# A change to a kernel

A Trainium2 kernel in raw Bass for eight cores. Each change is traced through the code before it is run; then its result is given, and at the end why.

## The inputs

The reference program's inputs, by name, type and shape, before any split over the cores:

~~~text
x: float32 [8, 1024, 128]
adj: int32 [1024, 1024]
L0_gnn_Wq: float32 [128, 128]
L0_gnn_bq: float32 [128]
L0_gnn_Wk: float32 [128, 128]
L0_gnn_bk: float32 [128]
L0_gnn_Wv: float32 [128, 128]
L0_gnn_bv: float32 [128]
L0_gnn_Wo: float32 [128, 128]
L0_gnn_bo: float32 [128]
L0_gnn_gamma: float32 [128]
L0_gnn_beta: float32 [128]
L1_gnn_W: float32 [128, 128]
L1_gnn_a: float32 [256, 1]
L2_gnn_wq: float32 [128, 128]
L2_gnn_bq: float32 [128]
L2_gnn_wk: float32 [128, 128]
L2_gnn_bk: float32 [128]
L2_gnn_wv: float32 [128, 128]
L2_gnn_bv: float32 [128]
L2_gnn_wo: float32 [128, 128]
L2_gnn_bo: float32 [128]
L3_gnn_W: float32 [8, 128, 16]
L3_gnn_a_src: float32 [8, 16]
L3_gnn_a_dst: float32 [8, 16]
L3_gnn_beta_tilde: float32 []
L3_gnn_W_out: float32 [128, 128]
~~~

## The kernel

This version passes the check below. Parts that the changes do not touch are left out, as marked.

~~~python
from contextlib import ExitStack
import numpy as np
import concourse.bass as bass
from concourse import mybir
F32 = mybir.dt.float32
F32R = mybir.dt.float32r
BF16 = mybir.dt.bfloat16
I32 = mybir.dt.int32
ACT = mybir.ActivationFunctionType
ALU = mybir.AluOpType
AX = mybir.AxisListType
P = 128
B, N, D = 8, 1024, 128
T = N // P
HALF = 512
NH = N // HALF
H0, DH0 = 4, 32
H3, DH3 = 8, 16
SLOT3 = 32
SCALE = 1.0 / float(np.sqrt(DH0))
E_HI, E_LO = float(np.exp(10.0)), float(np.exp(-10.0))
BIG = 1e38
FLOOR = -1e30
ALPHA = 0.2
PRIOR_EPS = 1e-6
LN_EPS = 1e-5
EXP_AND_LN = 6
RING = 6
UNITS0 = 2 * NH * T
CHUNKS0 = NH * T
CAPPED = range(7, 28, 4)
O0_AT = 24
PREPARE_AT = 3
MASK_AHEAD = 3
EDGES_AT = 4
EDGES_EARLY = 3
UNITS2 = T * H0
EARLY_HEADS = 1
WARM = 4
COPY_LAG, T_LAG, VALUES_LAG = 2, 1, 1
PT_RING = 8
CHUNKS3 = H3 * T // 4
REFILL = 3
SHARED = (3, 5, 9, 12)
G0_DONE = 13
FACTORS_SPREAD = (2, 3, 0, 1, 7, 4, 5, 6)
ROW_TILE = 32
FACTORS_KEPT = (3, 7, 2, 6)
def by_gpsimd(n):
    return (2, 3) if n in SHARED else (3,)
POOL_ORDER = [(n, k) for n in range(CHUNKS3) for k in by_gpsimd(n)]
VECTOR_ORDER = [(0, 2), (1, 2), (0, 0), (0, 1), (1, 0), (1, 1)]
# ... lines 53 to 57 left out
def tiles_until(order, n):
    return 1 + max(at for at, (m, _) in enumerate(order) if m <= n)
WQ, WK, WV, WO = 0, 1, 2, 3
WOUT3 = 8
MATRICES = ["L0_gnn_Wq", "L0_gnn_Wk", "L0_gnn_Wv", "L0_gnn_Wo", "L2_gnn_wq", "L2_gnn_wk", "L2_gnn_wv",
            "L2_gnn_wo", "L3_gnn_W_out"]
COLS = ["L0_gnn_bq", "L0_gnn_bk", "L2_gnn_bq", "L2_gnn_bk"]
ROWS = ["L0_gnn_bv", "L0_gnn_bo", "L0_gnn_gamma", "L0_gnn_beta", "L2_gnn_bv", "L2_gnn_bo",
        "L1_gnn_a", "L3_gnn_a_src", "L3_gnn_a_dst"]
SQUARE = len(MATRICES)
BV0, BO0, GAMMA, BETA, BV2, BO2, A1, _, A3_SRC, A3_DST = range(10)
SIGNALS = (
# ... lines 70 to 86 left out
    def __init__(self, eng, sem):
        self.eng, self.sem, self.n = eng, sem, 0
    def __call__(self, ins):
        self.n += 1
        ins.then_inc(self.sem, 1)
        self.eng.wait_ge(self.sem, self.n)
def blocks(ap):
    return ap.rearrange("p (t d) -> p t d", d=P)
def spread(ap, n):
    return ap.unsqueeze(2).broadcast_to((ap.shape[0], ap.shape[1], n))
def repeat(ap, n):
    return ap.unsqueeze(1).broadcast_to((ap.shape[0], n, ap.shape[1]))
def build(nc, a, out):
    with ExitStack() as ctx:
        def sb(name, shape, dt=F32):
            return ctx.enter_context(nc.sbuf_tensor(name, shape, dt))
        def sem(name):
            return ctx.enter_context(nc.semaphore(name))
# ... lines 105 to 115 left out
        ident = sb("ident", [P, P])
# ... lines 117 to 122 left out
        pick_q = sb("pick_q", [P, H0, 6, DH0], F32R)
        amax = sb("amax", [P, 8])
        xin = sb("xin", [P, N])
        xs = sb("xs", [P, N])
        hn = sb("hn", [P, N])
# ... lines 128 to 135 left out
        empty_row = mask_free[0:1, N:2 * N]
        scratch = pair[:, 1, :]
        cn3 = hn[:]
        v3 = sb("v3", [P, T, H3, SLOT3])
        bnst = sb("bnst", [P, T, 6])
        mv = sb("mv", [P, T, 2])
        veps, lnv, isd, nwt, rstd = (sb(n, [P, T]) for n in ("veps", "lnv", "isd", "nwt", "rstd"))
        dmax1 = sb("dmax1", [P, 2])
        small1 = sb("small1", [P, 4, T])
        small2 = sb("small2", [P, 3, UNITS2])
        dm1, c1, d1, rz1 = (small1[:, i, :] for i in range(4))
        v1 = pair[:].rearrange("p a (t c) -> p (a t) c", c=256)
        tiles1 = [ring[:, i, :] for i in range(RING)] + [xin[:], vn[:]]
# ... lines 149 to 158 left out
        with nc.sbuf_tensor("kq0", [P, 2, N], F32) as kq0:
            k0T, q0T = kq0[:, 0, :], kq0[:, 1, :]
        with (nc.sbuf_tensor("parts", [P, 4, N], F32R) as parts,
              nc.sbuf_tensor("stacks", [P, 2 * H0, N], F32R) as stacks):
# ... lines 163 to 167 left out
        psum = ctx.enter_context(nc.psum_tensor("psum", [P, 3, N], F32))
        acc = ctx.enter_context(nc.psum_tensor("acc", [P, NH, HALF], F32))
        def slot0(u):
            return (u if u < O0_AT else u + 1) % 3
        slot = [psum[:, i, :] for i in range(3)]
        def cap(u):
            return pair[:, 0, CAPPED.index(u) % 2 * HALF:(CAPPED.index(u) % 2 + 1) * HALF]
        def stack_at(i, h, of_q):
            return slot[(2 + 2 * h + of_q) % 3][:, i * HALF:(i + 1) * HALF]
        def stacked(i, h):
            return i * H0 + h + 1
        def tile3(n, k):
            if k in by_gpsimd(n):
                return pool_ring3[POOL_ORDER.index((n, k)) % len(pool_ring3)]
            return ring3[VECTOR_ORDER.index((n, k)) % len(ring3)]
# ... lines 183 to 189 left out
        S = {name: sem(name) for name in SIGNALS.split()}
# ... lines 191 to 194 left out
        def _(sp):
            for i in range(NH):
                cs = slice(i * HALF, (i + 1) * HALF)
                sp.dma_start(xin[:, cs], a["x"][:, cs]).then_inc(S[f"x_in{i}"], 16)
            sp.wait_ge(S["x_in1"], 16)
            for c in range(T):
                sp.dma_start(edge[:, c, :].bitcast(I32), a["adjT"][c * P:(c + 1) * P, :]).then_inc(adjT_in[c], 16)
            sp.dma_start(wT[:, 4:SQUARE, :], a["matrices"][:, 4:SQUARE, :]).then_inc(S["weights_in"], 16)
            sp.dma_start(w1[:, 0:P], a["L1_gnn_W"]).then_inc(S["weights_in"], 16)
            sp.dma_start(w3[:, 0:P], a["L3_gnn_W"]).then_inc(S["weights_in"], 16)
            sp.dma_start(beta3[:, 0:1], a["L3_gnn_beta_tilde"].broadcast_to((P, 1))).then_inc(S["weights_in"], 16)
            for c in range(T):
                if c >= 2:
                    sp.wait_ge(S["maskN_ready"], c - 1)
                sp.dma_start(adj_stage[:, c % 2, :].bitcast(I32),
                             a["adj"][c * P:(c + 1) * P, :]).then_inc(adj_in[c % 2], 16)
            for i in range(NH):
                cs = slice(i * HALF, (i + 1) * HALF)
                sp.wait_ge(S["x_done"], i + 1)
                sp.dma_start(out[:, cs], xs[:, cs]).then_inc(S["x_stored"], 16)
            sp.wait_ge(S["x_stored"], NH * 16)
        n_weights = 16 * 4
        @block.gpsimd
        def _(pool):
            pool.memset(ident[:], 0.0).then_inc(S["pool_link"], 1)
            pool.wait_ge(S["pool_link"], 1)
            pool.affine_select(out=ident[:], in_=ident[:], compare_op=ALU.not_equal, fill=1.0, base=0,
                               pattern=[[-1, P]], channel_multiplier=1).then_inc(S["pool_link"], 1)
            pool.memset(ones[:], 1.0)
            pool.memset(onesB[:], 1.0)
            pool.memset(pick_k[:].bitcast(F32), 0.0)
            pool.memset(pick_q[:].bitcast(F32), 0.0).then_inc(S["pool_link"], 1)
            pool.wait_ge(S["pool_link"], 3)
            pool.tensor_copy(identB[:], ident[:])
            for picked, at in ((pick_k, 1), (pick_k, 3), (pick_q, 2), (pick_q, 3)):
                last = pool.tensor_copy(picked[:, :, at, :], ident[:].rearrange("p (h f) -> p h f", h=H0))
            last.then_inc(S["consts"], 1)
            pool.wait_ge(S["hT_psum"], 2)
            pool.tensor_scalar(hn[:], hn[:], 0.0, None, ALU.max).then_inc(S["pool_link"], 1)
            pool.wait_ge(S["pool_link"], 4)
            pool.wait_ge(S["rows_in"], 16)
            pool.tensor_tensor(blocks(hn[:]), blocks(hn[:]), repeat(rows[:, BO0, :], T), ALU.add)
            pool.tensor_tensor(blocks(xin[:]), blocks(xin[:]), repeat(rows[:, BETA, :], T),
                               ALU.add).then_inc(S["biased"], 1)
            def upper_bound(u):
                half, c = u // 2 // T, u // 2 % T
                if half == 0:
                    pool.wait_ge(S["mask0_ready"], c + 1)
                if CAPPED.index(u) >= 2:
                    pool.wait_ge(S["p0_ready"], CAPPED[CAPPED.index(u) - 2] + 1)
                pool.tensor_scalar(cap(u), maskB[:, c, half * HALF:(half + 1) * HALF], E_HI, E_LO, ALU.add,
                                   ALU.max).then_inc(S["cap_ready"], 1)
            for m in range(CHUNKS0):
                for u in (2 * m + 4, 2 * m + 5):
                    if u in CAPPED:
                        upper_bound(u)
                if m % T and m < CHUNKS0 - 1:
                    half = slice(m // T * HALF, (m // T + 1) * HALF)
                    pool.wait_ge(S["ctx0_read"], m + 1)
                    if m % T > 1:
                        pool.wait_ge(S["ctx0_added"], m - m // T - 1)
                    pool.tensor_tensor(ctx0[:, half], ctx0[:, half], part0[:, m % 2, :],
                                       ALU.add).then_inc(S["ctx0_added"], 1)
            pool.wait_ge(S["s0_ready"], UNITS0)
            for c in range(T):
                if c == 1:
                    pool.wait_ge(S["h_ready"], 6)
                pool.wait_ge(adj_in[c % 2], 16 * (c // 2 + 1))
                pool.tensor_scalar(maskB[:, c, :], adj_stage[:, c % 2, :].bitcast(I32), 0.0, -BIG, ALU.is_equal,
                                   ALU.mult).then_inc(S["maskN_ready"], 1)
            pool.wait_ge(S["maskN_ready"], T)
            pool.memset(v3[:], 0.0).then_inc(S["v3_zero"], 1)
            pool.wait_ge(S["h_ready"], 6)
            pool.tensor_tensor(blocks(xs[:]), blocks(xs[:]), repeat(rows[:, BO2, :], T),
                               ALU.add).then_inc(S["biased"], 1)
            for c in range(T):
                pool.wait_ge(S["g_ready"], c + 1)
                pool.tensor_tensor(edge[:, c, :], edge[:, c, :], mask1[:, c, :], ALU.mult).then_inc(S["edge_ready"], 1)
            pool.wait_ge(S["edge_ready"], T)
            for n in range(CHUNKS3):
                for k in by_gpsimd(n):
                    tile = tile3(n, k)
                    pool.wait_ge(S["t3_ready"], POOL_ORDER.index((n, k)) + 1)
                    pool.tensor_tensor(tile, tile, edge[:, n % T, :], ALU.mult).then_inc(S["p3_pool"], 1)
        @block.tensor
        def _(pe):
            mm = nc.tensor.matmul
            def transpose_blocks(dst, src):
                for t in range(T):
                    last = nc.tensor.transpose(dst[:, t * P:(t + 1) * P], src[:, t * P:(t + 1) * P], ident[:])
                return last
            def transpose_half(dst, src, i):
                for t in range(i * T // 2, (i + 1) * T // 2):
                    last = nc.tensor.transpose(dst[:, t * P:(t + 1) * P], src[:, t * P:(t + 1) * P], ident[:])
                return last
            def keep_clock(dst, products):
                for _ in range(products):
                    mm(dst, ident[:], ident[:], start=True, stop=True)
            def h_transposed(layer, i, dst):
                pe.wait_ge(S["h_ready"], 2 * layer + i + 1)
                transpose_half(dst, hx, i).then_inc(S["hT_psum"], 1)
            def project_T(layer, dst, w, i):
                pe.wait_ge(S["hT_ready"], 2 * layer + i + 1)
                return mm(dst[:, i * HALF:(i + 1) * HALF], w, hT[:, i * HALF:(i + 1) * HALF],
                          start=True, stop=True)
            def project_rows(dst, lhs, w, i):
                for t in range(i * T // 2, (i + 1) * T // 2):
                    last = mm(dst[:, t * P:(t + 1) * P], lhs[:, t * P:(t + 1) * P], w, start=True, stop=True)
                return last
            def project_values(k):
                for i in range(2):
                    last = project_rows(acc[:].rearrange("p i c -> p (i c)"), hT, wT[:, 4 * k + WV, :], i)
                last.then_inc(S["v_psum"], 1)
# ... lines 308 to 321 left out
            def first_projections():
                values = acc[:].rearrange("p i c -> p (i c)")
                h_transposed(0, 0, slot[2])
                pe.wait_ge(S["weights0_in"], 2 * 16)
                for i in range(NH):
                    project_T(0, slot[0], wT[:, WK, :], i).then_inc(S["k_psum"], 1)
                    project_T(0, slot[1], wT[:, WQ, :], i).then_inc(S["q_psum"], 1)
                    if i == 0:
                        h_transposed(0, 1, slot[2])
                    last = project_rows(values, hT, wT[:, WV, :], i)
                last.then_inc(S["v_psum"], 1)
            def queries_keys():
                for i in range(NH):
                    h_transposed(2, i, slot[2])
                    if i == 1:
                        stack_heads(0, range(EARLY_HEADS, H0))
                    project_T(2, slot[0], wT[:, 4 + WK, :], i).then_inc(S["k_psum"], 1)
                    project_T(2, slot[1], wT[:, 4 + WQ, :], i).then_inc(S["q_psum"], 1)
                    if i == 0:
                        keep_clock(slot[2][:, HALF:HALF + P], WARM)
                        stack_heads(0, range(EARLY_HEADS))
                project_values(1)
                stack_heads(1)
            def layer0():
                def scores(n):
                    half, c = n // T, n % T
                    cols_q = slice(half * HALF, (half + 1) * HALF)
                    if 2 * n == O0_AT + 2:
                        pe.wait_ge(S["o0_read"], 1)
                    if n >= 1:
                        pe.wait_ge(S["e0_done"], 2 * n if 2 * n == O0_AT else 2 * n - 1)
                    dst = [slot[slot0(2 * n + h // 2)][:, h % 2 * HALF:(h % 2 + 1) * HALF] for h in range(H0)]
                    for h in range(H0):
                        hs = slice(h * DH0, (h + 1) * DH0)
                        last = mm(dst[h], k0T[hs, c * P:(c + 1) * P], q0T[hs, cols_q],
                                  start=True, stop=2 * n + h // 2 in CAPPED)
                    if half == 0:
                        pe.wait_ge(S["mask0_ready"], c + 1)
                    for u in (2 * n, 2 * n + 1):
                        if u in CAPPED:
                            continue
                        for i in range(2):
                            last = mm(dst[u % 2 * 2 + i], identB[:], maskB[:, c, cols_q], start=False, stop=True)
                        last.then_inc(S["s0_ready"], 2 if u + 1 in CAPPED else 1)
                def values(m):
                    c = m % T
                    pe.wait_ge(S["p0_ready"], 2 * m + 2)
                    if m == 0:
                        pe.wait_ge(S["v_ready"], 1)
                    for k, read, done in ((1, "z0_read", "z0_done"), (0, "ctx0_read", "pv0_done")):
                        if m >= 1:
                            pe.wait_ge(S[read], m)
                        for h in range(H0):
                            lhs = vn[:, c * P + h * DH0:c * P + (h + 1) * DH0] if k == 0 else ones[:, 0:DH0]
                            last = mm(acc[h * DH0:(h + 1) * DH0, k, :], lhs,
                                      ring[:, (2 * m + h // 2) % RING, (h % 2) * HALF:(h % 2 + 1) * HALF],
                                      start=True, stop=True)
                        last.then_inc(S[done], 1)
                pe.wait_ge(S["k0_ready"], NH)
                pe.wait_ge(S["q0_ready"], NH)
                for n in range(CHUNKS0):
                    scores(n)
                    if 2 * n + 2 == O0_AT:
                        pe.wait_ge(S["ctx0_added"], T - 1)
                        pe.wait_ge(S["ctx0_read"], T)
                        pe.wait_ge(S["e0_done"], O0_AT - 2)
                        project_rows(slot[O0_AT % 3], ctx0, wT[:, WO, :], 0).then_inc(S["o0_psum"], 1)
                    if n:
                        values(n - 1)
                values(CHUNKS0 - 1)
                pe.wait_ge(S["ctx0_read"], CHUNKS0)
                pe.wait_ge(S["ctx0_added"], CHUNKS0 - NH - 1)
                for t in range(T // 2, T):
                    bs, of_half = slice(t * P, (t + 1) * P), slice(t * P - HALF, (t + 1) * P - HALF)
                    mm(slot[0][:, bs], ctx0[:, bs], wT[:, WO, :], start=True, stop=False)
                    last = mm(slot[0][:, bs], part0[:, (CHUNKS0 - 1) % 2, of_half], wT[:, WO, :],
                              start=False, stop=True)
                last.then_inc(S["o0_psum"], 1)
# ... lines 400 to 430 left out
                def scores(w):
                    blk, h = w // H0, w % H0
                    if w >= 2:
                        pe.wait_ge(S["nm2_ready"], w - 1)
                    for i in range(NH):
                        cs = slice(i * HALF, (i + 1) * HALF)
                        last = mm(slot[1 - w % 2][:, cs], qs[:, h, blk * P:(blk + 1) * P], ks[:, h, cs],
                                  start=True, stop=True)
                    last.then_inc(S["s2_ready"], 1)
                def transposed(w):
                    pe.wait_ge(S["p2_ready"], w + 1)
                    for i, copied in enumerate(("t2_even", "t2_odd")):
                        if w:
                            pe.wait_ge(S[copied], w)
                        transpose_half(slot[2], ring[:, w % RING, :], i).then_inc(S["t2_psum"], 1)
# ... lines 446 to 471 left out
                def degrees(i):
                    for c in range(T):
                        last = mm(slot[2][0:1, i * HALF:(i + 1) * HALF], onesB[:],
                                  mask1[:, c, i * HALF:(i + 1) * HALF], start=(c == 0), stop=(c == T - 1))
                    last.then_inc(S["degree_psum"], 1)
# ... lines 477 to 507 left out
                def row_factor(h, dst, i, group):
                    rs, cs = slice(group * ROW_TILE, (group + 1) * ROW_TILE), slice(i * HALF, (i + 1) * HALF)
                    at = group * ROW_TILE + h
                    return mm(dst[i], ident[rs, at:at + 1].broadcast_to((ROW_TILE, P)), tB[rs, cs],
                              start=True, stop=True)
                def row_factors(heads, dsts):
                    for at, (h, dst) in enumerate(zip(heads, dsts)):
                        for i in range(NH):
                            last = row_factor(h, dst, i, (2 * at + i) % 4)
                        last.then_inc(S["r3_psum"], 1)
# ... lines 518 to 574 left out
        def _(act):
            link = Links(act, S["act_link"])
            go = nc.scalar.activation
            act.dma_start(wT[:, 0:4, :], a["matrices"][:, 0:4, :]).then_inc(S["weights0_in"], 16)
            with nc.allow_non_contiguous_dma("a few columns, once"):
                act.dma_start(cols[:], a["columns"]).then_inc(S["weights0_in"], 16)
            act.add_instruction(mybir.InstLoadActFuncSet(act_func_set_id=EXP_AND_LN,
                                                         name=nc.get_next_instruction_name(),
                                                         engine=mybir.EngineType.Activation))
            isds = [0]
            def inverse_deviation(i):
                ts = slice(i * T // 2, (i + 1) * T // 2)
                isds[0] += 1
                act.wait_ge(S["var_ready"], isds[0])
                link(go(lnv[:, ts], veps[:, ts], ACT.Ln))
                go(isd[:, ts], lnv[:, ts], ACT.Exp, scale=-0.5).then_inc(S["isd_ready"], 1)
            def h_transposed(layer, halves=range(2), at=0):
                for i in halves:
                    act.wait_ge(S["hT_psum"], 2 * layer + i + 1)
                    cs = slice(i * HALF, (i + 1) * HALF)
                    src = acc[:, i, :] if layer == 1 else slot[at][:, cs]
                    go(hT[:, cs], src, ACT.Relu, accum_out=hsum[:, i:i + 1]).then_inc(S["hT_ready"], 1)
            def keys0(i):
                cs = slice(i * HALF, (i + 1) * HALF)
                act.wait_ge(S["k_psum"], i + 1)
                go(k0T[:, cs], slot[0][:, cs], ACT.Identity, bias=cols[:, 1:2]).then_inc(S["k0_ready"], 1)
            def upper_parts(i):
                cs = slice(i * HALF, (i + 1) * HALF)
                act.wait_ge(S["k_psum"], NH + i + 1)
                go(k_parts[:, 0, cs], slot[0][:, cs], ACT.Identity, bias=cols[:, 3:4]).then_inc(S["k_hi"], 1)
                act.wait_ge(S["q_psum"], NH + i + 1)
                go(q_parts[:, 0, cs], slot[1][:, cs], ACT.Identity, bias=cols[:, 2:3]).then_inc(S["q_hi"], 1)
            def stacked_keys(i, heads=range(H0)):
                cs = slice(i * HALF, (i + 1) * HALF)
                for h in heads:
                    act.wait_ge(S["stack_psum"], 2 * stacked(i, h) - 1)
                    go(ks[:, h, cs], stack_at(i, h, 0), ACT.Copy).then_inc(S["k_stacked"], 1)
            def softplus():
                act.wait_ge(S["beta_e"], 1)
                link(go(beta3[:, 1:2], beta3[:, 1:2], ACT.Exp, scale=-1.0))
                go(beta3[:, 1:2], beta3[:, 1:2], ACT.Ln, bias=1.0).then_inc(S["beta_ready"], 1)
            def layer0():
                def weights(u):
                    act.wait_ge(S["s0_ready"], u + 1)
                    if u >= RING:
                        act.wait_ge(S["pv0_done"], (u - RING) // 2 + 1)
                    go(ring[:, u % RING, :], slot[slot0(u)], ACT.Exp, scale=SCALE).then_inc(S["e0_done"], 1)
                def inverse_sums(m):
                    act.wait_ge(S["z0_done"], m + 1)
                    if m >= 2:
                        act.wait_ge(S["ctx0_read"], m - 1)
                    go(rzs[:, m % 2, :], acc[:, 1, :], ACT.Ln).then_inc(S["z0_read"], 1)
                    act.wait_ge(S["z0_read"], m + 1)
                    go(rzs[:, m % 2, :], rzs[:, m % 2, :], ACT.Exp, scale=-1.0).then_inc(S["rz0_ready"], 1)
                def edge_mask(c):
                    act.wait_ge(S["edge_relu"], c + 1)
                    go(mask1[:, c, :], edge[:, c, :], ACT.Sign).then_inc(S["mask1_ready"], 1)
                for n in range(CHUNKS0):
                    if n >= 2:
                        inverse_sums(n - 2)
                    weights(2 * n)
                    if EDGES_AT < n <= EDGES_AT + T:
                        edge_mask(n - EDGES_AT - 1)
                    if n == PREPARE_AT + 1:
                        softplus()
                    if n == O0_AT // 2 + 2:
                        inverse_deviation(0)
                    weights(2 * n + 1)
                inverse_sums(CHUNKS0 - 2)
                inverse_deviation(0)
                inverse_sums(CHUNKS0 - 1)
            def edge_powers(chunks):
                for c in chunks:
                    act.wait_ge(S["mask1_ready"], c + 1)
                    link(go(edge[:, c, :], edge[:, c, :], ACT.Ln, scale=amax[:, 3:4], bias=amax[:, 4:5]))
                    go(edge[:, c, :], edge[:, c, :], ACT.Exp, scale=beta3[:, 2:3]).then_inc(S["g_ready"], 1)
            def layer1():
                edge_powers(range(1, EDGES_EARLY))
                act.wait_ge(S["s1_shifted"], 1)
                go(tB[:, 0:HALF], tA[:, 0:HALF], ACT.Exp, scale=-(1 - ALPHA)).then_inc(S["r1_ready"], 1)
                act.wait_ge(S["dm1_ready"], 1)
                go(c1, dm1, ACT.Exp, scale=1 - ALPHA)
                go(d1, dm1, ACT.Exp, scale=ALPHA).then_inc(S["c1_ready"], 1)
                act.wait_ge(S["s1_shifted"], 2)
                go(tB[:, HALF:N], tA[:, HALF:N], ACT.Exp, scale=-(1 - ALPHA)).then_inc(S["r1_ready"], 1)
                edge_powers(range(EDGES_EARLY, T))
                def negative(i):
                    cs = slice(i * HALF, (i + 1) * HALF)
                    act.wait_ge(S["neg1_ready"], i + 1)
                    go(tC[:, cs], tC[:, cs], ACT.Exp).then_inc(S["e1_ready"], 1)
                negative(0)
                inverse_deviation(0)
                h_transposed(2, [0], at=2)
                negative(1)
                upper_parts(0)
                inverse_deviation(1)
                stacked_keys(0, range(EARLY_HEADS))
                h_transposed(2, [1], at=2)
                stacked_keys(0, range(EARLY_HEADS, H0))
                upper_parts(1)
            def layer2():
                def weights(w):
                    act.wait_ge(S["nm2_ready"], w + 1)
                    go(ring[:, w % RING, :], ring[:, w % RING, :], ACT.Exp, scale=-1.0,
                       bias=nm2[:, w:w + 1], accum_out=z2[:, w:w + 1]).then_inc(S["p2_ready"], 1)
                def copy_odd(w):
                    act.wait_ge(S["t2_psum"], 2 * w + 2)
                    if w >= PT_RING:
                        act.wait_ge(S["pv2_done"], (w - PT_RING) // H0 + 1)
                    go(pT[w % PT_RING][:, HALF:N], slot[2][:, HALF:N], ACT.Copy).then_inc(S["t2_odd"], 1)
# ... lines 685 to 688 left out
                for w in range(UNITS2 - COPY_LAG, UNITS2):
                    copy_odd(w)
                for i in range(2):
                    cs = slice(i * HALF, (i + 1) * HALF)
                    act.wait_ge(S["rzT2_psum"], i + 1)
                    go(tC[:, cs], slot[0][:, cs], ACT.Copy).then_inc(S["rzT2_ready"], 1)
                for i in range(2):
                    inverse_deviation(i)
                act.wait_ge(S["nm2_ready"], UNITS2)
                for i in range(2):
                    cs = slice(i * HALF, (i + 1) * HALF)
                    act.wait_ge(S["degree_psum"], i + 1)
                    go(empty_row[:, cs], slot[2][0:1, cs], ACT.Relu, scale=-1.0,
                       bias=1.0).then_inc(S["empty_ready"], 1)
            def layer3():
                for i in range(2):
                    cs = slice(i * HALF, (i + 1) * HALF)
                    act.wait_ge(S["s3_shifted"], i + 1)
                    go(tB[:, cs], tA[:, cs], ACT.Exp, scale=-(1 - ALPHA)).then_inc(S["r3_ready"], 1)
                act.wait_ge(S["dm3_ready"], 1)
                go(c3, dm3, ACT.Exp, scale=1 - ALPHA)
                go(d3, dm3, ACT.Exp, scale=ALPHA).then_inc(S["c3_ready"], 1)
                def keep_factors(h, src):
                    act.wait_ge(S["r3_psum"], FACTORS_SPREAD.index(h) + 1)
                    go(fac3[h], src, ACT.Copy).then_inc(S["fac3_ready"], 1)
# ... lines 714 to 742 left out
                    act.wait_ge(S["cT3_psum"], i + 1)
                    go(tA[:, cs], slot[2][:, cs], ACT.Copy).then_inc(S["cT3_ready"], 1)
            act.wait_ge(S["x_in1"], 16)
            act.dma_start(rows[:].rearrange("p r c -> p (r c)"),
                          a["rows"].broadcast_to((P, (A3_DST + 1) * P))).then_inc(S["rows_in"], 16)
            for i in range(NH):
                inverse_deviation(i)
                h_transposed(0, [i], at=2)
                if i == 0:
                    act.wait_ge(S["weights0_in"], 2 * 16)
            for i in range(NH):
                keys0(i)
            layer0()
            h_transposed(1, [0])
            inverse_deviation(1)
            inverse_deviation(1)
            act.wait_ge(S["beta_e"], 2)
            act.wait_ge(S["adjf"], 1)
            edge_powers(range(1))
            h_transposed(1, [1])
            layer1()
            stacked_keys(1)
            layer2()
            h_transposed(3)
            layer3()
        @block.vector
        def _(v):
            link = Links(v, S["dve_link"])
            isds = [0]
            def half_blocks(i):
                return range(T) if i is None else range(i * T // 2, (i + 1) * T // 2)
            def block_stats(i, src):
                for t in half_blocks(i):
                    last = v.bn_stats(bnst[:, t, :], src[:, t * P:(t + 1) * P])
                link(last)
            def norm_stats(i, src):
                block_stats(i, src)
                half_stats(i)
            def half_stats(i):
                ts = half_blocks(i)
                for t in ts:
                    last = v.bn_aggr(mv[:, t, :], bnst[:, t, :])
                link(last)
                cs = slice(ts[0], ts[-1] + 1)
                v.tensor_scalar(veps[:, cs], mv[:, cs, 1], LN_EPS, None, ALU.add).then_inc(S["var_ready"], 1)
            def inverse_std(i):
                ts = half_blocks(i)
                cs = slice(ts[0], ts[-1] + 1)
                isds[0] += 1
                v.wait_ge(S["isd_ready"], isds[0])
                link(v.tensor_tensor(nwt[:, cs], isd[:, cs], isd[:, cs], ALU.mult))
                link(v.scalar_tensor_tensor(out=nwt[:, cs], in0=nwt[:, cs], scalar=-0.5, in1=veps[:, cs],
                                            op0=ALU.mult, op1=ALU.mult))
                link(v.scalar_tensor_tensor(out=rstd[:, cs], in0=nwt[:, cs], scalar=1.5, in1=isd[:, cs],
                                            op0=ALU.add, op1=ALU.mult))
            def norm_apply(i, dst, src):
                inverse_std(i)
                for t in half_blocks(i):
                    bs = slice(t * P, (t + 1) * P)
                    last = v.tensor_scalar(dst[:, bs], src[:, bs], mv[:, t, 0:1], rstd[:, t:t + 1],
                                           ALU.subtract, ALU.mult)
                return last
            def values(k):
                v.wait_ge(S["v_psum"], k + 1)
                if k == 0:
                    v.wait_ge(S["rows_in"], 16)
                v.tensor_tensor(blocks(vn[:]), blocks(acc[:].rearrange("p i c -> p (i c)")),
                                repeat(rows[:, (BV0, BV2)[k], :], T), ALU.add).then_inc(S["v_ready"], 1)
            def layer0_mask(c):
                v.wait_ge(adjT_in[c], 16)
                v.tensor_scalar(maskB[:, c, :], edge[:, c, :].bitcast(I32), 0.0, -BIG, ALU.is_equal,
                                ALU.mult).then_inc(S["mask0_ready"], 1)
            def queries0(i):
                cs = slice(i * HALF, (i + 1) * HALF)
                v.wait_ge(S["weights0_in"], 2 * 16)
                v.wait_ge(S["q_psum"], i + 1)
                v.tensor_scalar(q0T[:, cs], slot[1][:, cs], cols[:, 0:1], None, ALU.add).then_inc(S["q0_ready"], 1)
            def lower_parts(i):
                cs = slice(i * HALF, (i + 1) * HALF)
                for parts, src, col, hi, done in ((k_parts, slot[0], 3, "k_hi", "k_split"),
                                                  (q_parts, slot[1], 2, "q_hi", "q_split")):
                    v.wait_ge(S[hi], i + 1)
                    v.scalar_tensor_tensor(out=parts[:, 1, cs], in0=src[:, cs], scalar=cols[:, col:col + 1],
                                           in1=parts[:, 0, cs].bitcast(F32), op0=ALU.add,
                                           op1=ALU.subtract).then_inc(S[done], 1)
            def stacked_queries(i, heads=range(H0)):
                cs = slice(i * HALF, (i + 1) * HALF)
                for h in heads:
                    v.wait_ge(S["stack_psum"], 2 * stacked(i, h))
                    v.tensor_copy(qs[:, h, cs], stack_at(i, h, 1)).then_inc(S["q_stacked"], 1)
            def edges_as_floats(c):
                v.tensor_scalar(edge[:, c, :], edge[:, c, :].bitcast(I32), 0.0, 0.0, ALU.max, ALU.max,
                                accum_out=largest[:, c:c + 1]).then_inc(S["edge_relu"], 1)
# ... lines 836 to 849 left out
            def softplus_start():
                link(v.tensor_scalar(beta3[:, 1:2], beta3[:, 0:1], -1.0, None, ALU.mult))
                v.tensor_scalar(beta3[:, 3:4], beta3[:, 0:1], 0.0, None, ALU.max)
                link(v.tensor_tensor(beta3[:, 1:2], beta3[:, 1:2], beta3[:, 0:1], ALU.max))
                v.sem_inc(S["beta_e"], 1)
            def softplus_end():
                v.wait_ge(S["beta_ready"], 1)
                v.tensor_tensor(beta3[:, 2:3], beta3[:, 1:2], beta3[:, 3:4], ALU.add).then_inc(S["beta_e"], 1)
            def layer0():
                def clip(u):
                    v.wait_ge(S["e0_done"], u + 1)
                    tile = ring[:, u % RING, :]
                    if u in CAPPED:
                        heads = tile.rearrange("p (h q) -> p h q", h=2)
                        v.wait_ge(S["cap_ready"], CAPPED.index(u) + 1)
                        v.scalar_tensor_tensor(out=heads, in0=heads, scalar=E_LO, in1=repeat(cap(u), 2),
                                               op0=ALU.max, op1=ALU.min).then_inc(S["p0_ready"], 1)
                    else:
                        v.tensor_scalar(tile, tile, E_LO, E_HI, ALU.max, ALU.min).then_inc(S["p0_ready"], 1)
                def scale(m):
                    v.wait_ge(S["rz0_ready"], m + 1)
                    v.wait_ge(S["pv0_done"], m + 1)
                    half = slice(m // T * HALF, (m // T + 1) * HALF)
                    if m % T and m >= 2 and (m - 2) % T:
                        v.wait_ge(S["ctx0_added"], (m - 2) - (m - 2) // T)
                    dst = part0[:, m % 2, :] if m % T else ctx0[:, half]
                    v.tensor_tensor(dst, acc[:, 0, :], rzs[:, m % 2, :], ALU.mult).then_inc(S["ctx0_read"], 1)
                def residual(i):
                    cs = slice(i * HALF, (i + 1) * HALF)
                    v.wait_ge(S["biased"], 1)
                    v.wait_ge(S["o0_psum"], i + 1)
                    link(v.tensor_tensor(tA[:, cs], slot[O0_AT % 3 if i == 0 else 0][:, cs], hn[:, cs], ALU.add))
                    v.sem_inc(S["o0_read"], 1)
                def centre(i):
                    for t in half_blocks(i):
                        bs = slice(t * P, (t + 1) * P)
                        last = v.scalar_tensor_tensor(out=tA[:, bs], in0=tA[:, bs], scalar=mv[:, t, 0:1],
                                                      in1=rows[:, GAMMA, :], op0=ALU.subtract, op1=ALU.mult)
                    link(last)
                def scale_and_add(i):
                    inverse_std(i)
                    for t in half_blocks(i):
                        bs = slice(t * P, (t + 1) * P)
                        last = v.scalar_tensor_tensor(out=xs[:, bs], in0=tA[:, bs], scalar=rstd[:, t:t + 1],
                                                      in1=xin[:, bs], op0=ALU.mult, op1=ALU.add)
                    link(last)
                for n in range(CHUNKS0):
# ... lines 897 to 922 left out
                    if n == EDGES_AT + T:
                        v.wait_ge(S["edge_relu"], T)
                        v.tensor_reduce(amax[:, 0:1], largest[:], AX.X, ALU.max).then_inc(S["amax_t"], 1)
                scale(CHUNKS0 - 2)
                scale(CHUNKS0 - 1)
                norm_apply(0, hx, xs).then_inc(S["h_ready"], 1)
                residual(1)
                v.wait_ge(S["amax_tr"], 1)
                v.tensor_reduce(amax[0:1, 1:2], slot[0][0:1, 0:P], AX.X, ALU.max).then_inc(S["amax_row"], 1)
                norm_stats(1, tA)
                centre(1)
# ... lines 934 to 937 left out
                link(v.reciprocal(amax[:, 3:4], amax[:, 2:3]))
                v.tensor_scalar(amax[:, 4:5], amax[:, 3:4], PRIOR_EPS, None, ALU.mult).then_inc(S["adjf"], 1)
                v.wait_ge(S["d1_psum"], 1)
                v.tensor_reduce(dmax1[:, 0:1], slot[1][:, 0:HALF], AX.X, ALU.max)
                norm_apply(1, hx, xs).then_inc(S["h_ready"], 1)
            def layer1():
                v.wait_ge(S["d1_psum"], 2)
# ... lines 945 to 947 left out
                for i in range(2):
                    cs = slice(i * HALF, (i + 1) * HALF)
                    v.wait_ge(S["s1_psum"], i + 1)
                    v.tensor_scalar(tA[:, cs], slot[2][:, cs], dmax1[:, 0:1], -100.0, ALU.add,
                                    ALU.max).then_inc(S["s1_shifted"], 1)
                v.wait_ge(S["v1_psum"], 1)
                view = psum[:, 0:2, :].rearrange("p s (k c) -> p (s k) c", c=256)
                v.tensor_scalar(dm1, view[:, :, P], dmax1[:, 0:1], None, ALU.subtract).then_inc(S["dm1_ready"], 1)
                v.wait_ge(S["c1_ready"], 1)
                v.tensor_copy(v1[:, :, P], d1)
                v.tensor_tensor(v1[:, :, 0:P], view[:, :, 0:P], spread(d1, P), ALU.mult)
                v.wait_ge(S["r1_ready"], 2)
                for c in range(T):
                    v.wait_ge(S["mask1_ready"], c + 1)
                    v.scalar_tensor_tensor(out=tiles1[c], in0=tB[:], scalar=c1[:, c:c + 1],
                                           in1=mask1[:, c, :], op0=ALU.max, op1=ALU.mult).then_inc(S["p1_ready"], 1)
                for i in range(2):
                    cs, ts = slice(i * HALF, (i + 1) * HALF), slice(i * T // 2, (i + 1) * T // 2)
# ... lines 966 to 978 left out
            def layer2():
                def row_max(w):
                    v.wait_ge(S["s2_ready"], w + 1)
                    v.wait_ge(S["maskN_ready"], w // H0 + 1)
                    if w >= RING:
                        v.wait_ge(S["t2_psum"], 2 * (w - RING + 1))
                    v.tensor_tensor_reduce(out=ring[:, w % RING, :], in0=slot[1 - w % 2], in1=maskB[:, w // H0, :],
                                           scale=-SCALE, scalar=-FLOOR, op0=ALU.add, op1=ALU.min,
                                           accum_out=nm2[:, w:w + 1]).then_inc(S["nm2_ready"], 1)
                def copy_even(w):
                    v.wait_ge(S["t2_psum"], 2 * w + 1)
                    if w >= PT_RING:
                        v.wait_ge(S["pv2_done"], (w - PT_RING) // H0 + 1)
                    v.tensor_copy(pT[w % PT_RING][:, 0:HALF], slot[2][:, 0:HALF]).then_inc(S["t2_even"], 1)
# ... lines 993 to 1014 left out
                for i in range(2):
                    norm_apply(i, hx, xs).then_inc(S["h_ready"], 1)
            def layer3():
                for i in range(2):
# ... lines 1019 to 1022 left out
                v.tensor_scalar(diag3[:], ident[:, 0:H3], dmax3[:, 0:1], None,
                                ALU.mult).then_inc(S["dmax3_ready"], 1)
                v.wait_ge(S["s3_psum"], 1)
                for i in range(2):
                    cs = slice(i * HALF, (i + 1) * HALF)
                    v.tensor_scalar(tA[:, cs], slot[2][:, cs], dmax3[:, 0:1], -100.0, ALU.add,
                                    ALU.max).then_inc(S["s3_shifted"], 1)
                v.wait_ge(S["v3_psum"], 1)
                view = psum[:, 0:2, :].rearrange("p s (k c) -> p (s k) c", c=256)
# ... lines 1032 to 1039 left out
                v.wait_ge(S["c3_ready"], 1)
                v.tensor_scalar(nc3, c3, -1.0, None, ALU.mult).then_inc(S["nc3_ready"], 1)
                v.wait_ge(S["v3_zero"], 1)
                v.tensor_copy(v3[:, :, :, DH3], d3)
                d3w = spread(d3.rearrange("p t h -> p (t h)"), DH3).rearrange("p (t h) f -> p t h f", h=H3)
                v.tensor_tensor(v3[:, :, :, 0:DH3], view[:, :, 0:P].rearrange("p t (h f) -> p t h f", h=H3), d3w,
                                ALU.mult).then_inc(S["v3_ready"], 1)
                def normalise(g, i):
                    ts = half_blocks(i)
                    ws = slice(4 * ts[0], 4 * ts[-1] + 4)
                    nat = sums3_nat[g].rearrange("p (w c) -> p w c", c=SLOT3)
                    link(v.reciprocal(rz3[:, g, ws], nat[:, ws, DH3]))
                    dst = blocks(cn3)[:, ts[0]:ts[-1] + 1, g * 64:g * 64 + 64]
                    return v.tensor_tensor(dst.rearrange("p t (h f) -> p t h f", h=4),
                                           nat[:, ws, 0:DH3].rearrange("p (t h) f -> p t h f", h=4),
                                           spread(rz3[:, g, ws], DH3).rearrange("p (t h) f -> p t h f", h=4), ALU.mult)
                for at, (n, k) in enumerate(VECTOR_ORDER):
# ... lines 1057 to 1066 left out
                    v.scalar_tensor_tensor(out=tile3(n, k), in0=slot[k], scalar=c3[:, c, h:h + 1],
                                           in1=edge[:, c, :], op0=ALU.max, op1=ALU.mult).then_inc(S["p3_ready"], 1)
                    if (n, k) == (CHUNKS3 - 1, 1):
                        v.wait_ge(S["on3_psum"], 1)
# ... lines 1071 to 1075 left out
                for i in range(2):
                    cs = slice(i * HALF, (i + 1) * HALF)
                    v.wait_ge(S["o3_psum"], i + 1)
                    v.tensor_tensor(xs[:, cs], xs[:, cs], slot[0][:, cs], ALU.add).then_inc(S["x_done"], 1)
            v.wait_ge(S["x_in0"], 16)
            norm_stats(0, xin)
            v.wait_ge(S["x_in1"], 16)
            block_stats(1, xin)
            norm_apply(0, hx, xin).then_inc(S["h_ready"], 1)
            half_stats(1)
            norm_apply(1, hx, xin).then_inc(S["h_ready"], 1)
            queries0(0)
            layer0_mask(0)
            queries0(1)
            values(0)
            layer0()
# ... lines 1092 to 1112 left out
def kernel(**inputs):
# ... lines 1114 to 1117 left out
    aps = {name: nc.dram_tensor(f"in_{name}", value.shape, mybir.dt.from_np(value.dtype), kind="ExternalInput").ap()
           for name, value in per_core[0].items()}
    out = nc.dram_tensor("out_0", (P, N), F32, kind="ExternalOutput").ap()
# ... lines 1121 to 1126 left out
~~~

## The check

Each version is built for the chip and then run in the instruction-level simulator with its race detector on. The run must end, and the outputs must be finite and agree with the reference within bounds. A version can fail by a data race, a semaphore race, a deadlock, NaN or inf, wrong values, a read of memory that it has not written, or a refusal by the build. The simulator fills memory that was never written with NaN and refuses most reads of bytes that still belong to an earlier tile. The race detector takes semaphore waits and drains, with what follows from them, as order. Queue order serves between TensorE's matmuls and transposes, except in the row-tile case below; on another engine it does not order a compute instruction's write after an earlier compute instruction's read, whatever the distance. It also counts as data races, when nothing orders them, two engines on one PSUM bank and 32-partition quadrant, reads included; two matmuls from different row tiles of one tiling mode into one bank and quadrant; and two Pool instructions in which different Q7 cores both read or both write the same 16 partitions, the cores being counted from each operand's start partition. A wait on an engine's compute instruction covers its earlier compute instructions. Most reads of SBUF or PSUM bytes last written under another tensor's name are refused, padding included.

## Change 1, to the kernel above

~~~diff
--- before.py
+++ after.py
@@ -139,7 +139,7 @@
         v3 = sb("v3", [P, T, H3, SLOT3])
         bnst = sb("bnst", [P, T, 6])
         mv = sb("mv", [P, T, 2])
-        veps, lnv, isd, nwt, rstd = (sb(n, [P, T]) for n in ("veps", "lnv", "isd", "nwt", "rstd"))
+        rstd, minus_half = (sb(n, [P, T]) for n in ("rstd", "minus_half"))
         dmax1 = sb("dmax1", [P, 2])
         small1 = sb("small1", [P, 4, T])
         small2 = sb("small2", [P, 3, UNITS2])
@@ -216,22 +216,31 @@
         n_weights = 16 * 4
         @block.gpsimd
         def _(pool):
-            pool.memset(ident[:], 0.0).then_inc(S["pool_link"], 1)
-            pool.wait_ge(S["pool_link"], 1)
-            pool.affine_select(out=ident[:], in_=ident[:], compare_op=ALU.not_equal, fill=1.0, base=0,
-                               pattern=[[-1, P]], channel_multiplier=1).then_inc(S["pool_link"], 1)
+            link = Links(pool, S["pool_link"])
+            isds = [0]
+            def inverse_deviation(i):
+                ts = slice(i * T // 2, (i + 1) * T // 2)
+                isds[0] += 1
+                pool.wait_ge(S["var_ready"], isds[0])
+                link(pool.tensor_scalar(rstd[:, ts], mv[:, ts, 1], LN_EPS, None, ALU.add))
+                pool.tensor_tensor(rstd[:, ts], rstd[:, ts], minus_half[:, ts],
+                                   ALU.pow).then_inc(S["isd_ready"], 1)
+            link(pool.memset(ident[:], 0.0))
+            link(pool.affine_select(out=ident[:], in_=ident[:], compare_op=ALU.not_equal, fill=1.0, base=0,
+                                    pattern=[[-1, P]], channel_multiplier=1))
+            pool.memset(minus_half[:], -0.5)
             pool.memset(ones[:], 1.0)
             pool.memset(onesB[:], 1.0)
             pool.memset(pick_k[:].bitcast(F32), 0.0)
-            pool.memset(pick_q[:].bitcast(F32), 0.0).then_inc(S["pool_link"], 1)
-            pool.wait_ge(S["pool_link"], 3)
+            link(pool.memset(pick_q[:].bitcast(F32), 0.0))
             pool.tensor_copy(identB[:], ident[:])
             for picked, at in ((pick_k, 1), (pick_k, 3), (pick_q, 2), (pick_q, 3)):
                 last = pool.tensor_copy(picked[:, :, at, :], ident[:].rearrange("p (h f) -> p h f", h=H0))
             last.then_inc(S["consts"], 1)
+            for i in range(2):
+                inverse_deviation(i)
             pool.wait_ge(S["hT_psum"], 2)
-            pool.tensor_scalar(hn[:], hn[:], 0.0, None, ALU.max).then_inc(S["pool_link"], 1)
-            pool.wait_ge(S["pool_link"], 4)
+            link(pool.tensor_scalar(hn[:], hn[:], 0.0, None, ALU.max))
             pool.wait_ge(S["rows_in"], 16)
             pool.tensor_tensor(blocks(hn[:]), blocks(hn[:]), repeat(rows[:, BO0, :], T), ALU.add)
             pool.tensor_tensor(blocks(xin[:]), blocks(xin[:]), repeat(rows[:, BETA, :], T),
@@ -248,6 +257,8 @@
                 for u in (2 * m + 4, 2 * m + 5):
                     if u in CAPPED:
                         upper_bound(u)
+                if m in (O0_AT // 2 - 1, CHUNKS0 - 2):
+                    inverse_deviation(0)
                 if m % T and m < CHUNKS0 - 1:
                     half = slice(m // T * HALF, (m // T + 1) * HALF)
                     pool.wait_ge(S["ctx0_read"], m + 1)
@@ -255,18 +266,24 @@
                         pool.wait_ge(S["ctx0_added"], m - m // T - 1)
                     pool.tensor_tensor(ctx0[:, half], ctx0[:, half], part0[:, m % 2, :],
                                        ALU.add).then_inc(S["ctx0_added"], 1)
+            for i in range(2):
+                inverse_deviation(1)
             pool.wait_ge(S["s0_ready"], UNITS0)
+            pool.wait_ge(S["h_ready"], 4)
             for c in range(T):
                 if c == 1:
+                    for i in range(2):
+                        inverse_deviation(i)
                     pool.wait_ge(S["h_ready"], 6)
                 pool.wait_ge(adj_in[c % 2], 16 * (c // 2 + 1))
                 pool.tensor_scalar(maskB[:, c, :], adj_stage[:, c % 2, :].bitcast(I32), 0.0, -BIG, ALU.is_equal,
                                    ALU.mult).then_inc(S["maskN_ready"], 1)
             pool.wait_ge(S["maskN_ready"], T)
             pool.memset(v3[:], 0.0).then_inc(S["v3_zero"], 1)
-            pool.wait_ge(S["h_ready"], 6)
             pool.tensor_tensor(blocks(xs[:]), blocks(xs[:]), repeat(rows[:, BO2, :], T),
                                ALU.add).then_inc(S["biased"], 1)
+            for i in range(2):
+                inverse_deviation(i)
             for c in range(T):
                 pool.wait_ge(S["g_ready"], c + 1)
                 pool.tensor_tensor(edge[:, c, :], edge[:, c, :], mask1[:, c, :], ALU.mult).then_inc(S["edge_ready"], 1)
@@ -581,13 +598,6 @@
             act.add_instruction(mybir.InstLoadActFuncSet(act_func_set_id=EXP_AND_LN,
                                                          name=nc.get_next_instruction_name(),
                                                          engine=mybir.EngineType.Activation))
-            isds = [0]
-            def inverse_deviation(i):
-                ts = slice(i * T // 2, (i + 1) * T // 2)
-                isds[0] += 1
-                act.wait_ge(S["var_ready"], isds[0])
-                link(go(lnv[:, ts], veps[:, ts], ACT.Ln))
-                go(isd[:, ts], lnv[:, ts], ACT.Exp, scale=-0.5).then_inc(S["isd_ready"], 1)
             def h_transposed(layer, halves=range(2), at=0):
                 for i in halves:
                     act.wait_ge(S["hT_psum"], 2 * layer + i + 1)
@@ -637,11 +647,8 @@
                         edge_mask(n - EDGES_AT - 1)
                     if n == PREPARE_AT + 1:
                         softplus()
-                    if n == O0_AT // 2 + 2:
-                        inverse_deviation(0)
                     weights(2 * n + 1)
                 inverse_sums(CHUNKS0 - 2)
-                inverse_deviation(0)
                 inverse_sums(CHUNKS0 - 1)
             def edge_powers(chunks):
                 for c in chunks:
@@ -663,11 +670,9 @@
                     act.wait_ge(S["neg1_ready"], i + 1)
                     go(tC[:, cs], tC[:, cs], ACT.Exp).then_inc(S["e1_ready"], 1)
                 negative(0)
-                inverse_deviation(0)
                 h_transposed(2, [0], at=2)
                 negative(1)
                 upper_parts(0)
-                inverse_deviation(1)
                 stacked_keys(0, range(EARLY_HEADS))
                 h_transposed(2, [1], at=2)
                 stacked_keys(0, range(EARLY_HEADS, H0))
@@ -692,8 +697,6 @@
                     cs = slice(i * HALF, (i + 1) * HALF)
                     act.wait_ge(S["rzT2_psum"], i + 1)
                     go(tC[:, cs], slot[0][:, cs], ACT.Copy).then_inc(S["rzT2_ready"], 1)
-                for i in range(2):
-                    inverse_deviation(i)
                 act.wait_ge(S["nm2_ready"], UNITS2)
                 for i in range(2):
                     cs = slice(i * HALF, (i + 1) * HALF)
@@ -746,7 +749,6 @@
             act.dma_start(rows[:].rearrange("p r c -> p (r c)"),
                           a["rows"].broadcast_to((P, (A3_DST + 1) * P))).then_inc(S["rows_in"], 16)
             for i in range(NH):
-                inverse_deviation(i)
                 h_transposed(0, [i], at=2)
                 if i == 0:
                     act.wait_ge(S["weights0_in"], 2 * 16)
@@ -754,8 +756,6 @@
                 keys0(i)
             layer0()
             h_transposed(1, [0])
-            inverse_deviation(1)
-            inverse_deviation(1)
             act.wait_ge(S["beta_e"], 2)
             act.wait_ge(S["adjf"], 1)
             edge_powers(range(1))
@@ -779,24 +779,14 @@
                 block_stats(i, src)
                 half_stats(i)
             def half_stats(i):
-                ts = half_blocks(i)
-                for t in ts:
+                for t in half_blocks(i):
                     last = v.bn_aggr(mv[:, t, :], bnst[:, t, :])
-                link(last)
-                cs = slice(ts[0], ts[-1] + 1)
-                v.tensor_scalar(veps[:, cs], mv[:, cs, 1], LN_EPS, None, ALU.add).then_inc(S["var_ready"], 1)
-            def inverse_std(i):
-                ts = half_blocks(i)
-                cs = slice(ts[0], ts[-1] + 1)
+                last.then_inc(S["var_ready"], 1)
+            def wait_for_rstd():
                 isds[0] += 1
                 v.wait_ge(S["isd_ready"], isds[0])
-                link(v.tensor_tensor(nwt[:, cs], isd[:, cs], isd[:, cs], ALU.mult))
-                link(v.scalar_tensor_tensor(out=nwt[:, cs], in0=nwt[:, cs], scalar=-0.5, in1=veps[:, cs],
-                                            op0=ALU.mult, op1=ALU.mult))
-                link(v.scalar_tensor_tensor(out=rstd[:, cs], in0=nwt[:, cs], scalar=1.5, in1=isd[:, cs],
-                                            op0=ALU.add, op1=ALU.mult))
             def norm_apply(i, dst, src):
-                inverse_std(i)
+                wait_for_rstd()
                 for t in half_blocks(i):
                     bs = slice(t * P, (t + 1) * P)
                     last = v.tensor_scalar(dst[:, bs], src[:, bs], mv[:, t, 0:1], rstd[:, t:t + 1],
@@ -887,7 +877,7 @@
                                                       in1=rows[:, GAMMA, :], op0=ALU.subtract, op1=ALU.mult)
                     link(last)
                 def scale_and_add(i):
-                    inverse_std(i)
+                    wait_for_rstd()
                     for t in half_blocks(i):
                         bs = slice(t * P, (t + 1) * P)
                         last = v.scalar_tensor_tensor(out=xs[:, bs], in0=tA[:, bs], scalar=rstd[:, t:t + 1],
@@ -1080,9 +1070,8 @@
             v.wait_ge(S["x_in0"], 16)
             norm_stats(0, xin)
             v.wait_ge(S["x_in1"], 16)
-            block_stats(1, xin)
+            norm_stats(1, xin)
             norm_apply(0, hx, xin).then_inc(S["h_ready"], 1)
-            half_stats(1)
             norm_apply(1, hx, xin).then_inc(S["h_ready"], 1)
             queries0(0)
             layer0_mask(0)
~~~

### Trace

1. The hunks, in diff order.
 - Allocation: `veps, lnv, isd, nwt` go and `minus_half` [P, 8] comes; `rstd` stays.
 - Pool start: `Links` on `pool_link`, a Pool `inverse_deviation(i)` that writes `rstd` from `mv`, a memset of `minus_half`, and two calls before `hT_psum`.
 - Pool layer 0 loop: calls at m = 11 and m = 14. After it, two calls with i = 1, and a wait `h_ready` ≥ 4.
 - Pool mask loop: calls 0, 1 at c = 1. The `h_ready` ≥ 6 wait before the `xs` bias goes, and calls 0, 1 follow the bias.
 - Activation: its `inverse_deviation` and all its calls go.
 - Vector: `half_stats` loses `link(last)` and the `veps` write, and `var_ready` moves to the last `bn_aggr`. `inverse_std` becomes `wait_for_rstd`, a bare wait on `isd_ready`. The startup statistics of half 1 move ahead of the first `norm_apply`.

2. Space and initialisation. Five [P, 8] buffers become two, so SBUF shrinks. `minus_half` is written by `pool.memset(minus_half[:], -0.5)`, and the later `link(pool.memset(pick_q...))` waits on a later Pool instruction, which covers it. Both operands of the `ALU.pow` are SBUF fp32 of shape [P, 4], and nothing lies in PSUM. `mv` comes from `bn_aggr` before `var_ready`. The Trainium skill does not say whether a Pool `tensor_tensor` accepts pow; that remains a residual risk of a build refusal. Within the call, `link` separates the write of variance + eps from its read. Arithmetically (var + 1e-5)^(-0.5) is the value wanted.

3. Do the counts match?
 - Startup: Vector raises `var_ready` to 1 and 2. Pool answers with i = 0, 1, and Vector waits for `isd_ready` 1, 2.
 - Layer 0: half 0 twice (3, 4), then half 1 twice (5, 6). Pool's order is 0, 0, 1, 1, the same as the removed Activation order.
 - Layer 1: 0, 1 (7, 8). Layer 2: 0, 1 (9, 10).
 Ten calls replace ten, with the halves in the same order. The counts agree.

4. Can Pool block at m = 11? At m = 11 `upper_bound(27)` is issued first, and then Pool waits for `var_ready` 3. That follows `o0_psum` 1, for which PE waits on `ctx0_added` ≥ 7 and `ctx0_read` ≥ 8; Pool's adds for m = 1 to 7 give 7. The Vector loop body is left out, so its order comes from the old Activation code. There the wait for `var_ready` 3 stood at n = 14, before `inverse_sums(13)` at n = 15. `scale(13)` needs `rz0_ready` 14, so in the passing code Vector reached `var_ready` 3 before `scale(13)`. `scale(12)` needs `ctx0_added` ≥ 10 − 1 = 9, the add of m = 10, already done. `scale(13)` needs 10, the add of m = 11, which comes after the new call but is not needed before `var_ready` 3. No cycle appears here.

5. Can it block at m = 14? Pool waits for `var_ready` 4 with the adds up to m = 13 done, so `ctx0_added` = 12. `scale(14)` needs 12 − 1 = 11 and `scale(15)` needs 13 − 1 = 12. Both are met whichever side of them the statistics stand. After the call the add of m = 14 brings 13, which PE wants as `CHUNKS0 - NH - 1`. This place closes.

6. Later Pool waits. The calls 5 and 6 precede `h_ready` ≥ 4; that value is raised by `norm_apply(1, hx, xs)`, which needs `isd_ready` 6, already supplied. At c = 1 calls 7, 8 precede `h_ready` ≥ 6, and Vector needs exactly those calls to raise it. `maskN_ready` is then 1, and the printed user of higher values is `row_max` in layer 2, after layer 1. The removed second wait for 6 repeated the one at c = 1, so the `xs` bias still follows it. Calls 9, 10 follow `biased`, and the edge products after them are read in the printed code by layer 3 only. Parts of layers 1 and 2 are left out, but no printed line closes a cycle.

7. Are `rstd` and `mv` safe between engines? Pool rewrites `rstd` half 0 only after `var_ready` 3. That increment is on a Vector instruction later than the `norm_apply` reading it, and a wait covers an engine's earlier instructions. Before Vector rewrites `mv` of the same half it has waited on the matching `isd_ready`, hence after Pool's read. `bnst` is reused after that same chain. The cross-engine traffic is ordered.

8. The removed block on Vector took several waits with it. `inverse_std` used to contain three `link`s, which drained earlier Vector work. `norm_apply` reads `mv` and `rstd` after `v.wait_ge(S["isd_ready"], isds[0])`. Pool raised that after waiting for `var_ready` on the last `bn_aggr`, so the `bn_aggr` writes are ordered transitively. `tA` in `scale_and_add` is covered by `link(last)` at the end of `centre`. `dmax1[:, 0:1]` is written just before `norm_apply(1, hx, xs)`, and the old links there ordered it for layer 1; lines 945 to 947, which would show another link, are left out and support no finding.

9. Does every reader of `mv` on Vector go through that wait? `centre` does not. The printed layer 0 tail is `norm_stats(1, tA)` then `centre(1)`. Executed: `block_stats(1, tA)` issues `bn_stats` for t = 4..7 and links. `half_stats(1)` issues `bn_aggr(mv[:, t, :], ...)` for t = 4..7 and ends in `last.then_inc(S["var_ready"], 1)`. No `wait_ge` by Vector follows. Next is `scalar_tensor_tensor(out=tA[:, 512:640], ..., scalar=mv[:, 4, 0:1], ...)`, reading the mean that `bn_aggr` for t = 4 wrote. The trips t = 5, 6, 7 read `mv[:, 5..7, 0:1]` likewise.

10. Could something else order that pair? The block's own wait is in `block_stats`, before the `bn_aggr`s. The next waits are `link(last)` at the end of `centre` and later `isd_ready` 5, both after the reads. Before the change `link(last)` after `bn_aggr` stood exactly between. "VectorE: DVE Perf Modes" in the Trainium skill states that the drain between operations does not make a same-engine read after write safe, a [P, 1] statistic used as the next scalar operand being its case. It also says one intervening operation removed the stale read on silicon, and here three instructions lie between write and read. So values may well be right, but the detector takes semaphore waits and drains as order, and neither stands between these.

11. Other places. `centre(0)` has its surroundings in left-out lines, so `centre(1)` carries the finding. At startup, `norm_stats(1, xin)` and `norm_apply(0, ...)` touch different `mv` halves, and `norm_apply(0, ...)` waits for `isd_ready` 1. The Activation removals leave no printed wait on `isd_ready` or `var_ready` without a supplier.

12. Weighing. The unordered write and read of `mv[:, 4:8, 0:1]` on Vector exists on every schedule. A refusal of pow on Pool would be met earlier, at the build, but nothing printed supports it. A detector that accepts the distance of three instructions would let the version through. The forecast is a data race on `mv` between `bn_aggr` and `centre`.

Verdict before the run: it fails with a data race (chance of passing: 17 in 100).

### Result

The version failed with a data race.

~~~text
RaceCondition: Single-core race (core 0)
READ(mv) without proper synchronization with prior op WRITE(mv) which is DVE instruction #100, but this READ is only synchronized with DVE instructions through #99.
Prior Instruction I-2624 : DVE BNStatsAggregate wait:S[dve_link]>=8 out=[dt.float32@mv_set:[[16, 128], [1, 2]]] in=[dt.float32@bnst_set:[[48, 128], [1, 6]]] 
Current Instruction I-2639 : DVE TensorScalarPtr out=[dt.float32@tA_set:[[1024, 128], [1, 128]]] in=[dt.float32@tA_set:[[1024, 128], [1, 128]], dt.float32@mv_set:[[16, 128], [1, 1]], dt.float32@rows_set+256:[[1280, 128], [1, 128]]] op0=AluOpType.subtract reverse0=False op1=AluOpType.mult reverse1=False apply_transpose=False is_tensor_scalar_addr=False is_scalar_tensor_tensor=True is_tensor_tensor_scan=False negate_second_output=False 
~~~

## Trying a fix

Step 9 found this fault in `centre`. The message's write of `mv` is Vector instruction #100, a `bn_aggr`; the reader is covered only through #99. Its `tA_set` output without an offset points to `centre(0)`. Restoring the wait in `half_stats` serves both halves.

~~~diff
--- before.py
+++ after.py
@@ -782,5 +782,6 @@
                 for t in half_blocks(i):
                     last = v.bn_aggr(mv[:, t, :], bnst[:, t, :])
-                last.then_inc(S["var_ready"], 1)
+                link(last)
+                v.sem_inc(S["var_ready"], 1)
             def wait_for_rstd():
                 isds[0] += 1
~~~

Vector now waits for the last `bn_aggr`, and thereby for the earlier ones, before `centre` reads any mean. `var_ready` still rises once per call, after that wait, as `o0_read` does after its `link`, so Pool's ten waits keep their counts and `rstd` is safe to rewrite. The remaining risk is a pair that the removed links in `inverse_std` ordered, likely `dmax1` at left-out lines 945 to 947, or a wrong position of a Pool call. Chance of passing: 84 in 100.

The patched version passed the check.

The pass confirms that the wait after the last `bn_aggr` closes the race, for both halves, since both go through `half_stats`; the patched version was not run on a chip. The patch cures the fault and restores one removed line. The wait also stands in calls that no `centre` follows, and Pool's signal comes after it. The forecast's worry about left-out lines on `dmax1` did not come true.

## Why change 1 failed

The deciding rule is the check's: semaphore waits and drains give order, and on Vector distance gives none. Before the change `link(last)` in `half_stats` protected these reads. A signal on the last `bn_aggr` orders only what waits on it or on what follows from it, and `centre` did neither.

The Trainium skill's page "VectorE: DVE Perf Modes" reports that one intervening instruction removed the stale read. Three lie between here if `centre` directly follows its statistics, so harm on a chip is unclear.

The trace in hindsight. The forecast was right, and steps 9 and 10 decided it. The result settles step 12's doubt about distance: the detector does not accept intervening instructions as order. The pow operand on Pool, left open in step 2, was built without refusal, and the patched version keeps it. Steps 4 to 6 rested partly on left-out lines of layers 0 to 2; the patched version keeps those Pool calls and ends, so no deadlock lies there. Step 6 is wrong that `row_max` is the printed user of higher `maskN_ready` values: Sync also waits for them, up to 6, before it refills `adj_stage`. Those waits stand before further mask loads and the final stores; the load of chunk c needs only the masks through c − 2, which Pool makes before it waits for that load, so they close no cycle. Step 11 left `centre(0)` to unseen lines; the message reports that call, by the same cause.

To carry over. When a computation between two instructions of one engine moves to another engine and its local wait is removed, list every reader of the first instruction's output; those that do not pass through the other engine's answer, such as a per-partition mean read by `centre`, need another wait or drain that orders them after the write.
